# A change to a kernel

A Trainium2 kernel in raw Bass. Each change is traced through the code before it is run; then its result is given, and at the end why.

## The inputs

From the reference program:

~~~python
kernel_name = 'mk_conv_seq_d2_conv_nchw96_679cf8'
~~~

The reference program's inputs, by name, type and shape:

~~~text
x: float32 [32, 96, 56, 56]
L0_conv_conv_w: float32 [96, 1, 7, 7]
L0_conv_conv_b: float32 [96]
L0_conv_ln_g: float32 [96]
L0_conv_ln_b: float32 [96]
L0_conv_w1: float32 [96, 384]
L0_conv_b1: float32 [384]
L0_conv_w2: float32 [384, 96]
L0_conv_b2: float32 [96]
L0_conv_layer_scale: float32 [96, 1, 1]
L1_conv_conv_w: float32 [96, 1, 5, 5]
L1_conv_conv_b: float32 [96]
L1_conv_x_proj_w: float32 [14, 96]
L1_conv_dt_w: float32 [96, 6]
L1_conv_dt_b: float32 [96]
L1_conv_A_logs: float32 [96, 4]
L1_conv_Ds: float32 [96]
~~~

## The kernel

This version passes the check below. Parts that the changes do not touch are left out, as marked.

~~~python
from contextlib import ExitStack
import numpy as np
import concourse.bass as bass
from concourse import mybir
F32 = mybir.dt.float32
F32R = mybir.dt.float32r
ALU = mybir.AluOpType
ACT = mybir.ActivationFunctionType
AX_X = mybir.AxisListType.X
ds = bass.ds
IMAGES, C, H, W = 32, 96, 56, 56
L = H * W
GI = 4
GROUPS = IMAGES // GI
ROWS = 2
TOK = ROWS * W
IMG_BLK = H // ROWS
BLOCKS = GI * IMG_BLK
BLKS = 4
BT = BLKS * TOK
BANDS = L // BT
UNITS = GI * BANDS
BANK = 512
CQ = 4
QUNITS = C // CQ
TW = 4
K1, PAD1 = 7, 3
COLS1 = W + 2 * PAD1
WIN1 = ROWS * COLS1
KT1 = (ROWS + K1 - 1) // ROWS
NWIN1 = (H + 2 * PAD1) // ROWS
TURNS1 = -(-NWIN1 // TW)
SLOTS1 = 6
FF = 4 * C
FT = FF // 128
FS = 2
LN_EPS = 1e-5
CHUNK = 7
CHUNKS = BLOCKS // CHUNK
HELD = 2
K2, PAD2 = 5, 2
COLS2 = W + 2 * PAD2
WIN2 = ROWS * COLS2
KT2 = (ROWS + K2 - 1) // ROWS
NWIN2 = (H + 2 * PAD2) // ROWS
CB = 32
CBS = C // CB
TURNS2 = 2
TW2 = NWIN2 // TURNS2
SLOTS2 = 3
HALVES = 2
SLABS = 3
AHEAD = 5
ZSTEPS = 3
U_SLOTS = 3
U_AHEAD = U_SLOTS
H_SLOTS = 6
Y_LAG = 2
Z_SLOTS = 2
DA_SLOTS = 7
DA_LEAD = 5
Y_SLOTS = 2
N, R = 4, 6
EPS = 1e-9
LOG_EPS = float(np.log(np.float32(EPS)))
TILES = GI * C // 128
STEPS = TILES * N
DT0 = 2 * N * GI
ONE = DT0 + GI * R
XD = ONE + 1
assert (BANDS * STEPS) % DA_SLOTS == 0 and (BANDS * STEPS) % H_SLOTS == 0
assert TILES == CBS and GI * CB == 128
def window_copy(win, ps_stage, n):
    i, part = n // TURNS1, n % TURNS1
    a, z = part * TW, min((part + 1) * TW, NWIN1)
    return (win[:, :, i, a:z].rearrange("p c w -> p w c"),
            ps_stage[n % 2][0:WIN1, 0:(z - a) * C].rearrange("p (w c) -> p w c", c=C))
def layer0(nc, groups, x, t1, consts, x1):
    xrow = x.rearrange("b c h w -> (b c) (h w)")
    ximg = x.rearrange("b c h w -> (b c) h w")
    with ExitStack() as ctx:
        def sb(name, shape, dt=F32):
            return ctx.enter_context(nc.sbuf_tensor(name, shape, dt))
        def pb(name):
            return ctx.enter_context(nc.psum_tensor(name, [128, BANK], F32))
        def sem(name):
            return ctx.enter_context(nc.semaphore(name))
        ident = sb("ident1", [128, 128])
        w1 = sb("w1", [C, FF])
        w1_part = [sb(f"w1_{part}", [C, FF], F32R) for part in ("high", "low")]
        w2 = sb("w2", [128, FT, C])
        w2_part = [sb(f"w2_{part}", [128, FS, C], F32R) for part in ("high", "low")]
        b1 = sb("b1", [128, FT])
        b2 = sb("b2", [C, 1])
        gain = sb("gain", [C, 1])
        shift = sb("shift", [C, 1])
        scale_col = sb("scale_col", [C, 1])
        scale_row = sb("scale_row", [128, C])
        bias_row = sb("bias_row", [TOK, C])
        xpad = sb("xpad", [C, H + 2 * PAD1, COLS1])
        win = sb("win", [WIN1, C, GI, NWIN1])
        taps = [sb(f"taps1_{i}", [128, CQ, KT1, TOK]) for i in range(SLOTS1)]
        conv = sb("conv1", [TOK, BLOCKS, C])
# ... lines 104 to 167 left out
        def staged(k):
            return conv[0:C, :, :].rearrange("p b c -> p (b c)")[:, (k - 1) * L:k * L]
        BORDERS = 4
        TURNS = GI * TURNS1
        TURN = {BANDS * (i - 1) + 3 + k: i * TURNS1 + 2 * k for i in range(1, GI) for k in range(TURNS1 // 2)}
        PREPARED = 5
        last = groups - 1
        HELD_UNITS = range(UNITS - HELD, UNITS)
        @block.sync
        def _(sp):
            c = consts
            loads = [(ident[:, :], c["ident"]), (w1[:, :], c["w1"]),
                     (w2[:, :, :], c["w2"].rearrange("(t p) c -> p t c", p=128)),
                     (b1[:, :], c["b1"]),
# ... lines 182 to 187 left out
            def load_image(f, i):
                sp.dma_start(xpad[:, PAD1:PAD1 + H, PAD1:PAD1 + W],
                             ximg[ds((f * GI + i) * C, C), :, :]).then_inc(xpad_ready, 16)
            def load_taps(q):
                slot = q % SLOTS1
                sp.dma_start(taps[slot][:, :, :, :], t1[q]).then_inc(taps_ready[slot], 16)
            def load_xres(f, u):
                sp.dma_start(xres[u % 2][:, :],
                             xrow[ds((f * GI + u // BANDS) * C, C), (u % BANDS) * BT:(u % BANDS + 1) * BT]
                             ).then_inc(xres_ready[u % 2], 16)
            sp.dma_start(*loads[0]).then_inc(ident_in, 16)
            sp.wait_ge(xpad_zero, BORDERS)
            load_image(0, 0)
            for k in range(1, GI):
                sp.dma_start(staged(k), xrow[k * C:(k + 1) * C, :]).then_inc(staged_in, 16)
            load_taps(0)
            for dst, src in loads[1:]:
                sp.dma_start(dst, src).then_inc(consts_in, 16)
            for q in range(1, SLOTS1):
                load_taps(q)
            load_xres(0, 0)
            load_xres(0, 1)
            def next_image(f):
                sp.wait_ge(win_turned, f * TURNS)
                load_image(f, 0)
            def conv_taps(g, more):
                for q in range(QUNITS):
                    if more or q + SLOTS1 < QUNITS:
                        sp.wait_ge(conv_done, g * QUNITS + q + 1)
                        load_taps((q + SLOTS1) % QUNITS)
            def unit(g, u, more):
                if more and (u == 0 or u % BANDS == BANDS - 1) and (u + 1) // BANDS + 1 < GI:
                    i = (u + 1) // BANDS + 1
                    sp.wait_ge(win_turned, (g + 1) * TURNS + TURNS1 * i)
                    load_image(g + 1, i)
                sp.wait_ge(x1_done, g * UNITS + u + 1)
                sp.dma_start(x1[ds((g * GI + u // BANDS) * C, C), (u % BANDS) * BT:(u % BANDS + 1) * BT],
                             x1o[u % 2][:, :]).then_inc(x1_stored[u % 2], 16)
                if u + 2 < UNITS:
                    load_xres(g, u + 2)
                elif more:
                    load_xres(g + 1, u + 2 - UNITS)
            def group(g, after):
                for u in range(UNITS - HELD):
                    unit(g, u, True)
                if after:
                    next_image(g + 2)
                conv_taps(g + 1, after)
                for u in HELD_UNITS:
                    unit(g, u, True)
            assert last > 1
            next_image(1)
# ... lines 240 to 243 left out
            for u in range(UNITS):
                unit(last, u, False)
            for p in range(2):
                sp.wait_ge(x1_stored[p], 16 * (groups * UNITS // 2 + 1))
        @block.gpsimd
        def _(pool):
# ... lines 250 to 253 left out
            def rstd(g, c):
                pool.wait_ge(ln_var_ready, g * CHUNKS + c + 1)
                nc.gpsimd.tensor_tensor(ln_rstd[c % 2][:, :], ln_var[c % 2][:, :], minus_half[:, :],
                                        ALU.pow).then_inc(rstd_ready, 1)
            def h_low_part(g, u):
                for t in range(FS):
                    pool.wait_ge(h_high_ready, (g * UNITS + u) * FS + t + 1)
                    nc.gpsimd.tensor_tensor(h_low[u % 2][:, t, :], act_h[u % 2][:, t, :], h_high[u % 2][:, t, :],
                                            ALU.subtract).then_inc(h_low_ready[t], 1)
            def unit(g, u):
                h_low_part(g, u)
                for c, step in ln_at[u]:
                    if step == 4:
                        rstd(g, c)
            def group(g):
                for u in range(UNITS - HELD):
                    unit(g, u)
                for c, u in enumerate(HELD_UNITS):
                    unit(g, u)
                    rstd(g + 1, c)
            rstd(0, 0)
# ... lines 275 to 277 left out
            for u in range(UNITS):
                unit(last, u)
        @block.vector
        def _(dve):
# ... lines 282 to 302 left out
            def keep_windows(f, n):
                dve.wait_ge(win_turned, f * TURNS + n + 1)
                nc.vector.tensor_copy(*window_copy(win, ps_stage, n)).then_inc(win_kept_dve, 1)
            def channel_sums(g, k):
                dve.wait_ge(conv_kept, g * QUNITS + 2 * k + 2)
                nc.vector.tensor_reduce(ln_part[:, :, k], conv[:, :, 2 * k * CQ:(2 * k + 2) * CQ], AX_X,
                                        ALU.add).then_inc(ln_part_ready, 1)
            def ln(g, c, step):
# ... lines 311 to 328 left out
                elif step == 4:
                    dve.wait_ge(ln_ss_ready, n)
                    nc.vector.tensor_scalar(ln_var[k][:, :], ln_ss[k][:, :], 1.0 / C, LN_EPS, ALU.mult,
                                            ALU.add).then_inc(ln_var_ready, 1)
                else:
                    dve.wait_ge(rstd_ready, n)
                    nc.vector.tensor_tensor(blocks, blocks, ln_rstd[k][:, :].unsqueeze(2).broadcast_to(wide),
                                            ALU.mult).then_inc(ln_scaled, 1)
            def normed(g, u):
                dve.wait_ge(hn_high_ready, g * UNITS + u + 1)
                nc.vector.tensor_tensor(hn_low[u % 2][:, :], ps_back[0:C, 0:BT], hn_high[u % 2][:, :],
                                        ALU.subtract).then_inc(hn_ready, 1)
            def residual(g, u):
                dve.wait_ge(down_done, g * UNITS + u + 1)
                dve.wait_ge(xres_ready[u % 2], (g * (UNITS // 2) + u // 2 + 1) * 16)
                dve.wait_ge(x1_stored[u % 2], (g * (UNITS // 2) + u // 2 + 1) * 16)
                nc.vector.scalar_tensor_tensor(x1o[u % 2][:, :], ps_down[u % 2][0:C, 0:BT], b2[:, 0:1],
                                               xres[u % 2][:, :], ALU.add, ALU.add).then_inc(x1_done, 1)
            def keep_conv(g):
                for q in range(QUNITS):
                    dve.wait_ge(conv_done, g * QUNITS + q + 1)
                    nc.vector.tensor_tensor(
                        conv[:, :, q * CQ:(q + 1) * CQ].rearrange("p b c -> p c b"),
                        ps_stage[q % 2][0:TOK, 0:CQ * BLOCKS].rearrange("p (c b) -> p c b", c=CQ),
                        bias_row[:, q * CQ:(q + 1) * CQ].unsqueeze(2).broadcast_to([TOK, CQ, BLOCKS]),
                        ALU.add).then_inc(conv_kept, 1)
                    if q > 0 and q % 2 == 0:
                        channel_sums(g, q // 2 - 1)
                channel_sums(g, QUNITS // 2 - 1)
                dve.wait_ge(ln_part_ready, (g + 1) * (QUNITS // 2))
            def begin(g, more, held):
                a, b = HELD_UNITS
                for c, step in ((0, 0), (0, 1), (1, 0), (0, 2), (1, 1), (0, 3), (0, 4), ("windows", 0),
# ... lines 362 to 371 left out
                    elif more:
                        keep_windows(g + 1, step)
            def unit(g, u, more):
                if u + 1 < UNITS:
                    normed(g, u + 1)
# ... lines 377 to 386 left out
            def group(g, after):
                for u in range(UNITS - HELD):
                    unit(g, u, True)
                normed(g, UNITS - 1)
                residual(g, UNITS - HELD - 1)
                keep_conv(g + 1)
                begin(g + 1, after, True)
# ... lines 394 to 411 left out
        def _(act):
            def keep_windows(f, n):
                act.wait_ge(win_turned, f * TURNS + n + 1)
                nc.scalar.activation(*window_copy(win, ps_stage, n), ACT.Copy).then_inc(win_kept_act, 1)
            def square(g, c):
                act.wait_ge(ln_centred, g * CHUNKS + c + 1)
                nc.scalar.activation(sq[c % 2][:, :, :], conv[:, c * CHUNK:(c + 1) * CHUNK, :],
                                     ACT.Square).then_inc(sq_ready, 1)
            def hn_high_part(g, u):
                act.wait_ge(back_done, g * UNITS + u + 1)
                nc.scalar.activation(hn_high[u % 2][:, :], ps_back[0:C, 0:BT],
                                     ACT.Copy).then_inc(hn_high_ready, 1)
            def gelu(g, u):
                if u >= 2:
                    act.wait_ge(down_done, g * UNITS + u - 1)
                for t in range(FT):
                    act.wait_ge(up_done, (g * UNITS + u) * FT + t + 1)
                    nc.scalar.activation(act_h[u % 2][:, t, :], ps_up[t][:, 0:BT], ACT.Gelu,
                                         bias=b1[:, t:t + 1]).then_inc(gelu_done, 1)
            def h_high_part(g, u, t):
                act.wait_ge(gelu_done, (g * UNITS + u) * FT + t + 1)
                nc.scalar.activation(h_high[u % 2][:, t, :], act_h[u % 2][:, t, :], ACT.Copy).then_inc(h_high_ready, 1)
            def begin(g, more, held):
# ... lines 435 to 456 left out
                if more:
                    keep_windows(g + 1, 5)
            def unit(g, u, more):
                gelu(g, u)
                if more and u == 0:
# ... lines 462 to 471 left out
            def group(g, after):
                for u in range(UNITS - HELD):
                    unit(g, u, True)
                hn_high_part(g, UNITS - 1)
                begin(g + 1, after, True)
# ... lines 477 to 487 left out
        def _(pe):
            def turn_windows(f, first, n):
# ... lines 490 to 497 left out
                for j, w in enumerate(range(part * TW, min((part + 1) * TW, NWIN1))):
                    mm = nc.tensor.transpose(ps_stage[n % 2][0:WIN1, j * C:(j + 1) * C],
                                             pixels[:, w * WIN1:(w + 1) * WIN1], ident[0:C, 0:C])
                mm.then_inc(win_turned, 1)
            def convolve(g):
                pe.wait_ge(win_kept_dve, (g + 1) * (TURNS // 2))
                pe.wait_ge(win_kept_act, (g + 1) * (TURNS // 2))
                for q in range(QUNITS):
# ... lines 506 to 508 left out
                    for c in range(CQ):
                        for k in range(KT1):
                            mm = nc.tensor.matmul(
                                ps_stage[q % 2][0:TOK, c * BLOCKS:(c + 1) * BLOCKS],
                                taps[q % SLOTS1][0:WIN1, c, k, :],
# ... lines 514 to 516 left out
            def back(g, u):
                pe.wait_ge(ln_scaled, g * CHUNKS + (u * BLKS + BLKS - 1) // CHUNK + 1)
                if u >= 1:
                    pe.wait_ge(hn_ready, g * UNITS + u)
                for j in range(BLKS):
                    mm = nc.tensor.transpose(ps_back[0:C, j * TOK:(j + 1) * TOK],
                                             conv[:, u * BLKS + j, :], ident[0:TOK, 0:TOK])
                mm.then_inc(back_done, 1)
            def up(g, u):
                pe.wait_ge(hn_ready, g * UNITS + u + 1)
                for t in range(FT):
                    if u > 0:
                        pe.wait_ge(gelu_done, (g * UNITS + u - 1) * FT + t + 1)
                    cols = slice(t * 128, (t + 1) * 128)
                    nc.tensor.matmul(ps_up[t][:, 0:BT], w1_part[0][:, cols], hn_high[u % 2][:, :],
                                     start=True, stop=False)
                    nc.tensor.matmul(ps_up[t][:, 0:BT], w1_part[1][:, cols], hn_high[u % 2][:, :],
                                     start=False, stop=False)
                    nc.tensor.matmul(ps_up[t][:, 0:BT], w1_part[0][:, cols], hn_low[u % 2][:, :],
                                     start=False, stop=True).then_inc(up_done, 1)
            def down(g, u):
                total = ps_down[u % 2][0:C, 0:BT]
                if u >= 2:
                    pe.wait_ge(x1_done, g * UNITS + u - 1)
                for t in range(FS):
                    pe.wait_ge(h_high_ready, (g * UNITS + u) * FS + t + 1)
                    for part in range(2):
                        nc.tensor.matmul(total, w2_part[part][:, t, :], h_high[u % 2][:, t, :],
                                         start=(t == 0 and part == 0), stop=False)
                for t in range(FS, FT):
                    pe.wait_ge(gelu_done, (g * UNITS + u) * FT + t + 1)
                    nc.tensor.matmul(total, w2[:, t, :], act_h[u % 2][:, t, :], start=False, stop=False)
                for t in range(FS):
                    pe.wait_ge(h_low_ready[t], g * UNITS + u + 1)
                    mm = nc.tensor.matmul(total, w2_part[0][:, t, :], h_low[u % 2][:, t, :],
                                          start=False, stop=(t == FS - 1))
                mm.then_inc(down_done, 1)
            def begin(g, more, held):
# ... lines 555 to 569 left out
                if more:
                    for n in (4, 5):
                        turn_windows(g + 1, False, n)
            def unit(g, u, more):
                up(g, u)
                if more and u == 0:
                    for n in (6, 7):
                        turn_windows(g + 1, False, n)
                if u + 1 < UNITS:
                    back(g, u + 1)
                if more and u in TURN:
                    turn_windows(g + 1, False, TURN[u])
                    turn_windows(g + 1, False, TURN[u] + 1)
                if u > 0:
                    down(g, u - 1)
            def group(g, after):
                for u in range(UNITS - HELD):
                    unit(g, u, True)
                back(g, UNITS - 1)
                down(g, UNITS - HELD - 1)
                convolve(g + 1)
                begin(g + 1, after, True)
# ... lines 592 to 595 left out
            for t in range(FT):
                mm = nc.tensor.matmul(ps_down[0][:, t:t + 1], w1[:, t * 128:(t + 1) * 128], shift[:, 0:1],
                                      start=True, stop=True)
            mm.then_inc(shift_done, 1)
# ... lines 600 to 605 left out
            for u in range(UNITS):
                unit(last, u, False)
            down(last, UNITS - 1)
def layer1(nc, groups, x1, t2, consts, out):
    x1img = x1.rearrange("r (h w) -> r h w", h=H)
    bc = nc.dram_tensor("bc_dram", (BANDS, N, 2, GI, BT), F32, kind="Internal").ap()
    with ExitStack() as ctx:
        def sb(name, shape, dt=F32):
            return ctx.enter_context(nc.sbuf_tensor(name, shape, dt))
        def pb(name):
            return ctx.enter_context(nc.psum_tensor(name, [128, BANK], F32))
        def sem(name):
            return ctx.enter_context(nc.semaphore(name))
# ... lines 619 to 621 left out
        one_rows = sb("one_rows", [XD, 1])
        skip = sb("skip", [128, TILES, 128])
        ds_col = sb("ds_col", [128, TILES])
        conv_bias = sb("conv_bias", [128, TILES])
# ... lines 626 to 630 left out
        win = [sb(f"win2_{i}", [WIN2, CB, GI, NWIN2]) for i in range(2)]
        taps = [sb(f"taps2_{i}", [128, CQ, KT2, TOK]) for i in range(SLOTS2)]
        conv = sb("conv2", [TOK, IMG_BLK, GI * C])
        xs = sb("xs", [128, TILES, L])
        xd = sb("xd", [XD, BT])
        z_log = [sb(f"z_log{i}", [128, BT]) for i in range(Z_SLOTS)]
# ... lines 637 to 644 left out
        h_last = sb("h_last", [128, STEPS])
        y = [sb(f"y{i}", [128, BT]) for i in range(Y_SLOTS)]
        ps_front = [pb(f"ps_front{i}") for i in range(2)]
        ps_prep = [pb(f"ps_prep{i}") for i in range(2)]
        ps_q = [pb(f"ps_q{i}") for i in range(2)]
        ps_y = [pb(f"ps_y{i}") for i in range(Y_SLOTS)]
        no_q = ps_q[0][:, BT:BT + 1]
        consts_in = sem("consts2_in")
        prepared = sem("prepared2")
        slab_ready = [sem(f"slab_ready{i}") for i in range(SLABS)]
        taps_ready = [sem(f"taps2_ready{i}") for i in range(SLOTS2)]
        front_done = sem("front_done")
        front_kept = sem("front_kept")
# ... lines 658 to 678 left out
        y_added = sem("y_added")
        y_kept = sem("y_kept")
        y_stored = [sem(f"y_stored{i}") for i in range(Y_SLOTS)]
        block = ctx.enter_context(nc.Block())
        last = groups - 1
        CONSTS = 16 * 6
        BORDERS = 4
        PREPARED = 4 + TILES + 1
        S = BANDS * STEPS
        RUNS = BANDS * TILES
        KEPT = (BANDS - 1) * STEPS
        CONVS = CB // CQ
        turns = [[("turn", cb, i, p) for i in range(GI) for p in range(TURNS2)] for cb in range(CBS)]
        assert len(turns[0]) == CONVS
        units, schedule, backs = [], [[] for _ in range(S)], [[] for _ in range(S)]
        def place(step, unit):
            for piece in range(HALVES if unit[0] == "conv" else 1):
                schedule[step + piece].append((len(units), piece))
            units.append(unit)
        def place_backs(step, runs):
            for t, b in runs:
                backs[step].append(len(units))
                units.append(("back", t, b, 0))
        for k in range(CONVS):
            place(k, turns[0][k])
        for cb in range(CBS):
            for k in range(CONVS):
                if cb + 1 < CBS:
                    step = CONVS + (cb * CONVS + k) * (HALVES + 1)
                else:
                    step = CONVS + cb * CONVS * (HALVES + 1) + k * HALVES
                if step == 3 * STEPS - 1 + (STEPS - 1) % 2 - 1:
                    place_backs(step, [(0, b) for b in range(3)])
# ... lines 712 to 714 left out
                if cb + 1 < CBS:
                    place(step + HALVES, turns[cb + 1][k])
        place_backs(6 * STEPS, [(2, b) for b in range(6)] + [(0, 5), (1, 5)])
        EARLY = len(units)
        place_backs(0, [(t, BANDS - 1) for t in range(TILES)])
        FRONT = len(units)
        assert FRONT == CBS * (GI * TURNS2 + CONVS) + RUNS and max(len(pieces) for pieces in schedule) == 1
        bank = [ps_front[(i + (i >= EARLY)) % 2] for i in range(FRONT)]
        unit_step = [None] * FRONT
        for step in range(S):
            for i, piece in schedule[step]:
                if piece == 0:
                    unit_step[i] = step
        kept_at = [[] for _ in range(S)]
        for step in range(S):
            for i, piece in schedule[step]:
                if units[i][0] == "turn" or piece == HALVES - 1:
                    kept_at[step + 1].append(i)
        turn_unit = [units.index(("turn", k // GI, k % GI, TURNS2 - 1)) for k in range(CBS * GI)]
        conv_unit = [units.index(("conv", k // CONVS, k % CONVS, 0)) for k in range(QUNITS)]
        back_unit = {(t, b): units.index(("back", t, b, 0)) for t in range(TILES) for b in range(BANDS)}
        PROJECT_AT = (0, 0, 1)
        XD_AT = 2
        STORE_XD_AT = 3
        DELTA_AT = (3, 5, 7)
        Z_AT = (4, 6, 8)
        SUM_AT = (7, 9, 11)
        DXS_AT, DXS_NOW = (8, 10), 1
        LOAD_B_AT, LOAD_C_AT, LOAD_C_NOW = (6, 7, 8, 9), (10, 11), {0: 2, 1: 3}
        def z_bank(t):
            return ps_prep[(1 + t) % 2]
        def y_uses(g, r):
            k = r % Y_SLOTS
            return g * len(range(k, RUNS, Y_SLOTS)) + r // Y_SLOTS
        def next_band(g, b):
            return (g, b + 1) if b + 1 < BANDS else (g + 1, 0)
        @block.sync
        def _(sp):
            sp.dma_start(ident[:, :], consts["ident"]).then_inc(ident_in, 16)
            small = [(xproj[:, :, :], consts["xproj"]),
# ... lines 755 to 758 left out
                     (a_neg[:, :, :], consts["a_logs"])]
            def load_slab(f, first, k):
                if k >= SLABS:
                    sp.wait_ge(front_done, f * FRONT + turn_unit[k - SLABS] + 1)
                elif not first:
                    sp.wait_ge(front_done, (f - 1) * FRONT + turn_unit[k - SLABS] + 1)
                rows = slice(CB * (k % SLABS), CB * (k % SLABS) + CB)
                sp.dma_start(xpad[rows, PAD2:PAD2 + H, PAD2:PAD2 + W],
                             x1img[ds((f * GI + k % GI) * C + CB * (k // GI), CB), :, :]
                             ).then_inc(slab_ready[k % SLABS], 16)
            def load_taps(f, first, k):
                if k >= SLOTS2:
                    sp.wait_ge(front_done, f * FRONT + conv_unit[k - SLOTS2] + 1)
                elif not first:
                    sp.wait_ge(front_done, (f - 1) * FRONT + conv_unit[k - SLOTS2] + 1)
                sp.dma_start(taps[k % SLOTS2][:, :, :, :], t2[k]).then_inc(taps_ready[k % SLOTS2], 16)
            loads = [(load_slab, k, turn_unit[k] - TURNS2 + 1) for k in range(CBS * GI)]
            loads += [(load_taps, k, conv_unit[k]) for k in range(QUNITS)]
            loads.sort(key=lambda load: load[2])
            sp.wait_ge(xpad_zero, BORDERS)
            for n, (load, k, _) in enumerate(loads):
                if n == SLABS:
                    for dst, src in small:
                        sp.dma_start(dst, src).then_inc(consts_in, 16)
                load(0, True, k)
            def store(g, r):
                b, t = r // TILES, r % TILES
                sp.wait_ge(y_kept, g * RUNS + r + 2)
                sp.dma_start(out.rearrange("(i c) l -> c i l", c=C)[t * CB:(t + 1) * CB, ds(g * GI, GI),
                                                                    b * BT:(b + 1) * BT],
                             y[r % Y_SLOTS][:, :]).then_inc(y_stored[r % Y_SLOTS], 16)
            def store_xd(f, b):
                sp.wait_ge(xd_ready, f * BANDS + b + 1)
                sp.dma_start(bc[b].rearrange("n k m l -> (n k m) l"), xd[0:DT0, :]).then_inc(xd_stored, 16)
            def row(b, which, n):
                return bc[b, n, which].partition_broadcast(CB)
            def load_b(f, b, n, first=False):
                if first:
                    sp.wait_ge(xd_stored, 16)
                else:
                    sp.wait_ge(u_done, f * S + b * STEPS - N + n + 1)
                sp.dma_start(b_rows[n][:, :], row(b, 0, n)).then_inc(b_in[n], 16)
            def load_c(f, b, n, first=False):
                if not first:
                    sp.wait_ge(hc_done, f * S + b * STEPS - N + n + 1)
                sp.dma_start(c_rows[n][:, :], row(b, 1, n)).then_inc(c_in[n], 16)
            def first_slabs(f):
                for load, k, _ in loads[:SLABS]:
                    load(f, False, k)
            def group(g, ahead, first=False):
                todo = loads[SLABS:] if ahead else []
                for s in range(S):
                    b, j = s // STEPS, s % STEPS
                    f, fb = next_band(g, b)
                    if ahead == 2 and s == S - 2 * STEPS:
                        first_slabs(g + 2)
                    while todo and unit_step[todo[0][2]] <= s + AHEAD:
                        load, k, _ = todo.pop(0)
                        load(g + 1, False, k)
                    if ahead or b + 1 < BANDS:
                        if j == STORE_XD_AT:
                            store_xd(f, fb)
                        if j in LOAD_B_AT:
                            load_b(f, fb, LOAD_B_AT.index(j))
                        if j in LOAD_C_AT:
                            load_c(f, fb, LOAD_C_AT.index(j))
                    if j in LOAD_C_NOW and not (first and b == 0):
                        load_c(g, b, LOAD_C_NOW[j])
                    if s >= N + Y_LAG + 1 and (s - N - Y_LAG - 1) % N == 0:
                        store(g, (s - N - Y_LAG - 1) // N)
                store(g, RUNS - 1)
            assert last > 1
            first_slabs(1)
            store_xd(0, 0)
            for n in range(N):
                load_b(0, 0, n, True)
            for n in range(N):
                load_c(0, 0, n, True)
            group(0, 2, True)
            with sp.Fori(1, last - 1) as g:
                group(g, 2)
            group(last - 1, 1)
            group(last, 0)
            for k in range(Y_SLOTS):
                sp.wait_ge(y_stored[k], (groups * len(range(k, RUNS, Y_SLOTS)) + 1) * 16)
        @block.gpsimd
        def _(pool):
            nc.gpsimd.memset(zeros[:, :], 0.0).then_inc(prepared, 1)
            nc.gpsimd.memset(q_first[:, :], float(np.float32(1) / np.float32(EPS))).then_inc(prepared, 1)
            nc.gpsimd.memset(log_eps[:, 0:1], -LOG_EPS).then_inc(prepared, 1)
            for k in range(Y_SLOTS):
                pool.sem_inc(y_stored[k], 16)
            pool.sem_inc(y_kept, 1)
            pool.sem_inc(h_done, 1)
            pool.sem_inc(gated, 1)
            pool.sem_inc(y_added, H_SLOTS)
            pool.wait_ge(prepared, PREPARED)
            def times_x(f, b, t, first=False):
                pool.wait_ge(delta_ready, f * RUNS + b * TILES + t + 1)
                if not first:
                    pool.wait_ge(u_done, (f * BANDS + b - 1) * STEPS + (t + 1) * N)
                nc.gpsimd.tensor_tensor(dxs[:, t, :], delta[:, t, :], xs[:, t, b * BT:(b + 1) * BT],
                                        ALU.mult).then_inc(dxs_ready, 1)
            def times_b(g, s, first=False):
                b, t, n = s // STEPS, s % STEPS // N, s % N
                if t == 0:
                    pool.wait_ge(b_in[n], (g * BANDS + b + 1) * 16)
                if n == 0:
                    pool.wait_ge(dxs_ready, g * RUNS + s // N + 1)
                if not first:
                    pool.wait_ge(gated, g * S + s - U_SLOTS + 2)
                nc.gpsimd.tensor_tensor(u[s % U_SLOTS][:, :], dxs[:, t, :], b_rows[n][:, :],
                                        ALU.mult).then_inc(u_done, 1)
            def times_c(g, s):
                b, t, n = s // STEPS, s % STEPS // N, s % N
                if t == 0:
                    pool.wait_ge(c_in[n], (g * BANDS + b + 1) * 16)
                pool.wait_ge(h_done, g * S + s + 2)
                if b + 1 < BANDS:
                    nc.gpsimd.tensor_tensor(h_last[:, s % STEPS:s % STEPS + 1], h[s % H_SLOTS][:, BT - 1:BT],
                                            zeros[:, 0:1], ALU.add).then_inc(h_kept, 1)
                    pool.wait_ge(h_kept, g * KEPT + s + 1)
                nc.gpsimd.tensor_tensor(h[s % H_SLOTS][:, :], h[s % H_SLOTS][:, :], c_rows[n][:, :],
                                        ALU.mult).then_inc(hc_done, 1)
            def group(g, more, first=False):
                for s in range(S):
                    b, j = s // STEPS, s % STEPS
                    f, fb = next_band(g, b)
                    prepare = more or b + 1 < BANDS
                    if s > 0:
                        times_c(g, s - 1)
                    if prepare and j in DXS_AT:
                        times_x(f, fb, DXS_AT.index(j))
                    if j == DXS_NOW:
                        times_x(g, b, TILES - 1, b == 0 and first)
                    if prepare and j + U_AHEAD == STEPS - N:
                        pool.wait_ge(xd_stored, (f * BANDS + fb + 1) * 16)
                    if s + U_AHEAD < S:
                        times_b(g, s + U_AHEAD)
                    elif more:
                        times_b(g + 1, s + U_AHEAD - S)
                times_c(g, S - 1)
# ... lines 901 to 909 left out
        def _(dve):
# ... lines 911 to 915 left out
            for t in range(TILES):
                nc.vector.tensor_scalar(skip[:, t, :], ident[:, :], ds_col[:, t:t + 1], None,
                                        ALU.mult).then_inc(prepared, 1)
            dve.wait_ge(a_ready, 1)
            nc.vector.tensor_scalar(a_neg[:, :, :], a_neg[:, :, :], -1.0, None, ALU.mult).then_inc(prepared, 1)
            def sum_delta(f, b, t, first=False):
                n = f * RUNS + b * TILES + t + 1
                dve.wait_ge(z_step, n * ZSTEPS)
                if not first:
                    dve.wait_ge(d_a_ready, (f * BANDS + b - 1) * STEPS + (t + 1) * N)
                    dve.wait_ge(dxs_ready, n - TILES)
                nc.vector.scalar_tensor_tensor(delta[:, t, :], z_bank(t)[:, 0:BT], 0.0, z_log[t % Z_SLOTS][:, :],
                                               ALU.max, ALU.add).then_inc(delta_ready, 1)
            def scan_q(g, s):
                b, j = s // STEPS, s % STEPS
                dve.wait_ge(d_a_ready, g * S + s + 1)
                dve.wait_ge(h_done, g * S + max(s, 1))
                if s > 1:
                    dve.wait_ge(q_kept, g * KEPT + min(s - 1, KEPT))
                first = q_first[:, 0:1] if b == 0 else q_last[:, j:j + 1]
                nc.vector.tensor_tensor_scan(ps_q[s % 2][:, 0:BT], d_a[s % DA_SLOTS][:, :],
                                             no_q.broadcast_to([128, BT]), first,
                                             ALU.mult, ALU.add).then_inc(q_done, 1)
            def keep_q(g, s):
                b, j = s // STEPS, s % STEPS
                if b + 1 < BANDS:
                    dve.wait_ge(q_done, g * S + s + 1)
                    nc.vector.tensor_copy(q_last[:, j:j + 1], ps_q[s % 2][:, BT - 1:BT]).then_inc(q_kept, 1)
            def gate(g, s):
                b = s // STEPS
                dve.wait_ge(q_done, g * S + s + 1)
                if b + 1 < BANDS:
                    dve.wait_ge(q_kept, g * KEPT + s + 1)
                dve.wait_ge(u_done, g * S + s + 1)
                nc.vector.scalar_tensor_tensor(ps_q[s % 2][:, 0:BT], ps_q[s % 2][:, 0:BT], 1.0, u[s % U_SLOTS][:, :],
                                               ALU.min, ALU.mult).then_inc(gated, 1)
            def scan_h(g, s):
                b, j = s // STEPS, s % STEPS
                dve.wait_ge(gated, g * S + s + 2)
                dve.wait_ge(y_added, g * S + s + 1)
                first = zeros[:, 0:1]
                if b > 0:
                    dve.wait_ge(h_kept, g * KEPT + s - STEPS + 1)
                    first = h_last[:, j:j + 1]
                nc.vector.tensor_tensor_scan(h[s % H_SLOTS][:, :], d_a[s % DA_SLOTS][:, :], ps_q[s % 2][:, 0:BT], first,
                                             ALU.mult, ALU.add).then_inc(h_done, 1)
            def group(g, more):
                scan_q(g, 0)
                for s in range(S):
                    b, j = s // STEPS, s % STEPS
                    f, fb = next_band(g, b)
                    keep_q(g, s)
                    gate(g, s)
                    if (more or b + 1 < BANDS) and j in SUM_AT:
                        sum_delta(f, fb, SUM_AT.index(j))
                    if s + 1 < S:
                        scan_q(g, s + 1)
                    scan_h(g, s)
# ... lines 974 to 980 left out
        def _(act):
            def keep_front(f, i):
                kind, cb, k, p = units[i]
                act.wait_ge(front_done, f * FRONT + i + 1)
                if kind == "turn":
                    src = bank[i][0:WIN2, 0:TW2 * CB].rearrange("p (w c) -> p w c", c=CB)
                    dst = win[cb % 2][:, :, k, p * TW2:(p + 1) * TW2].rearrange("p c w -> p w c")
                else:
                    src = bank[i][0:TOK, 0:CQ * BLOCKS].rearrange("p (c i b) -> p c i b", c=CQ, i=GI)
                    dst = conv[:, :, cb * 128:(cb + 1) * 128].rearrange("p b (c i) -> p c i b",
                                                                        i=GI)[:, k * CQ:(k + 1) * CQ, :, :]
                nc.scalar.activation(dst, src, ACT.Copy).then_inc(front_kept, 1)
            def silus(f, burst):
                act.preload_act_table_set("silu_and_others")
                for i in burst:
                    _, t, b, _ = units[i]
                    act.wait_ge(front_done, f * FRONT + i + 1)
                    nc.scalar.activation(xs[:, t, b * BT:(b + 1) * BT], bank[i][:, 0:BT], ACT.Silu,
                                         bias=conv_bias[:, t:t + 1]).then_inc(front_kept, 1)
                act.preload_act_table_set("natural_log_exp_and_others")
            def keep_xd(f, b, first=False):
                act.wait_ge(xd_done, f * BANDS + b + 1)
                if not first:
                    act.wait_ge(z_done, (f * BANDS + b) * TILES)
                    act.wait_ge(xd_stored, (f * BANDS + b) * 16)
                nc.scalar.activation(xd[:, :], ps_prep[0][0:XD, 0:BT], ACT.Identity,
                                     bias=one_rows[:, 0:1]).then_inc(xd_ready, 1)
            def softplus(f, b, t, late, first=False):
                n = (f * RUNS + b * TILES + t) * ZSTEPS
                z = z_log[t % Z_SLOTS][:, :]
                if late:
                    act.wait_ge(z_step, n + 2)
                    nc.scalar.activation(z, z, ACT.Ln, bias=1.0).then_inc(z_step, 1)
                    return
                act.wait_ge(z_done, f * RUNS + b * TILES + t + 1)
                if t >= Z_SLOTS:
                    act.wait_ge(delta_ready, f * RUNS + b * TILES + t - Z_SLOTS + 1)
                elif not first:
                    act.wait_ge(delta_ready, f * RUNS + b * TILES)
                nc.scalar.activation(z, z_bank(t)[:, 0:BT], ACT.Abs).then_inc(z_step, 1)
                act.wait_ge(z_step, n + 1)
                nc.scalar.activation(z, z, ACT.Exp, scale=-1.0).then_inc(z_step, 1)
            def clip_a(g, s, first=False):
                b, t, n = s % S // STEPS, s % STEPS // N, s % N
                if n == 0:
                    act.wait_ge(delta_ready, g * RUNS + s // N + 1)
                if not first:
                    act.wait_ge(h_done, g * S + s - DA_SLOTS + 2)
                nc.scalar.activation(d_a[s % DA_SLOTS][:, :], delta[:, t, :], ACT.Relu, bias=log_eps[:, 0:1],
                                     scale=a_neg[:, t, n:n + 1]).then_inc(clipped, 1)
            def exp_a(g, s):
                act.wait_ge(clipped, g * S + s + 1)
                nc.scalar.activation(d_a[s % DA_SLOTS][:, :], d_a[s % DA_SLOTS][:, :], ACT.Exp,
                                     bias=LOG_EPS).then_inc(d_a_ready, 1)
            def keep_y(g, r):
                act.wait_ge(y_added, g * S + (r + 1) * N + H_SLOTS)
                act.wait_ge(y_stored[r % Y_SLOTS], (y_uses(g, r) + 1) * 16)
                nc.scalar.activation(y[r % Y_SLOTS][:, :], ps_y[r % Y_SLOTS][:, 0:BT], ACT.Copy).then_inc(y_kept, 1)
            def group(g, more):
                for s in range(S):
                    b, j = s // STEPS, s % STEPS
                    f, fb = next_band(g, b)
                    ahead = s + DA_LEAD
                    if more or ahead < S:
                        clip_a(g, ahead)
                    if more:
                        for i in kept_at[s]:
                            keep_front(g + 1, i)
                    if s >= N + Y_LAG and (s - N - Y_LAG) % N == 0:
                        keep_y(g, (s - N - Y_LAG) // N)
                    if more or ahead < S:
                        exp_a(g, ahead)
                    if more or b + 1 < BANDS:
                        if j == XD_AT:
                            keep_xd(f, fb)
                        if j - 1 in Z_AT:
                            softplus(f, fb, Z_AT.index(j - 1), True)
                        if j in Z_AT:
                            softplus(f, fb, Z_AT.index(j), False)
                    if s == 0:
                        silus(g, backs[0])
                    elif more and backs[s]:
                        silus(g + 1, backs[s])
                keep_y(g, RUNS - 1)
            act.preload_act_table_set("natural_log_exp_and_others")
            act.wait_ge(consts_in, CONSTS)
# ... lines 1067 to 1084 left out
            group(last, False)
        @block.tensor
        def _(pe):
            def front_waits(f, i, first=False):
                kind, cb, k, p = units[i]
                need = i if i == EARLY else i - 1
                if kind == "turn":
                    slab = cb * GI + k
                    pe.wait_ge(slab_ready[slab % SLABS], (f * (CBS * GI // SLABS) + slab // SLABS + 1) * 16)
                elif kind == "conv":
                    n = cb * CONVS + k
                    pe.wait_ge(taps_ready[n % SLOTS2], (f * (QUNITS // SLOTS2) + n // SLOTS2 + 1) * 16)
                    need = max(need, units.index(("turn", cb, GI - 1, TURNS2 - 1)) + 1)
                else:
                    need = max(need, units.index(("conv", cb, CONVS - 1, 0)) + 1)
                if need > 0 or not first:
                    pe.wait_ge(front_kept, f * FRONT + need)
            def front(i, piece):
                kind, cb, k, p = units[i]
                if kind == "turn":
                    slab = cb * GI + k
                    rows = slice(CB * (slab % SLABS), CB * (slab % SLABS) + CB)
                    pixels = xpad[rows, :, :].rearrange("p r w -> p (r w)")
                    for w in range(TW2):
                        mm = nc.tensor.transpose(bank[i][0:WIN2, w * CB:(w + 1) * CB],
                                                 pixels[:, (p * TW2 + w) * WIN2:(p * TW2 + w + 1) * WIN2],
                                                 ident[rows, rows])
                else:
                    n = cb * (CB // CQ) + k
                    for c in range(piece * CQ // HALVES, (piece + 1) * CQ // HALVES):
                        for w in range(KT2):
                            mm = nc.tensor.matmul(
                                bank[i][0:TOK, c * BLOCKS:(c + 1) * BLOCKS],
                                taps[n % SLOTS2][0:WIN2, c, w, :],
                                win[cb % 2][:, k * CQ + c, :, w:w + IMG_BLK],
                                start=(w == 0), stop=(w == KT2 - 1))
                if kind == "turn" or piece == HALVES - 1:
                    mm.then_inc(front_done, 1)
            def back(f, i):
                _, t, b, _ = units[i]
                front_waits(f, i)
                for j in range(BLKS):
                    mm = nc.tensor.transpose(bank[i][:, j * TOK:(j + 1) * TOK],
                                             conv[:, b * BLKS + j, t * 128:(t + 1) * 128], ident[0:TOK, 0:TOK])
                mm.then_inc(front_done, 1)
            def project(f, b, t, first=False):
                pe.wait_ge(front_kept, f * FRONT + back_unit[t, b] + 1)
                if t == 0 and not first:
                    pe.wait_ge(delta_ready, f * RUNS + (b - 1) * TILES + 2)
                mm = nc.tensor.matmul(ps_prep[0][0:XD, 0:BT], xproj[:, t, :], xs[:, t, b * BT:(b + 1) * BT],
                                      start=(t == 0), stop=(t == TILES - 1))
                if t == TILES - 1:
                    mm.then_inc(xd_done, 1)
            def delta_rows(f, b, t, first=False):
                if t == 0:
                    pe.wait_ge(xd_ready, f * BANDS + b + 1)
                    if not first:
                        pe.wait_ge(delta_ready, f * RUNS + b * TILES)
                if t == 2:
                    pe.wait_ge(delta_ready, f * RUNS + b * TILES + 1)
                z = z_bank(t)
                nc.tensor.matmul(z[:, 0:BT], dtw[:, t, :], xd[:, :],
                                 start=True, stop=True).then_inc(z_done, 1)
            def add_y(g, s):
                b, t, n = s // STEPS, s % STEPS // N, s % N
                r = b * TILES + t
                total = ps_y[r % Y_SLOTS][:, 0:BT]
                if n == 0:
                    pe.wait_ge(y_kept, g * RUNS + max(r - Y_SLOTS + 1, 0) + 1)
                    nc.tensor.matmul(total, skip[:, t, :], xs[:, t, b * BT:(b + 1) * BT],
                                     start=True, stop=False)
                pe.wait_ge(hc_done, g * S + s + 1)
                nc.tensor.matmul(total, ident[:, :], h[s % H_SLOTS][:, :],
                                 start=False, stop=(n == N - 1)).then_inc(y_added, 1)
            def group(g, more):
                for s in range(S):
                    b, j = s // STEPS, s % STEPS
                    f, fb = next_band(g, b)
                    starts = [i for i, piece in schedule[s] if piece == 0] if more else []
                    burst = backs[s] if more or s == 0 else []
                    if not burst:
                        for i in starts:
                            front_waits(g + 1, i)
                    if s >= Y_LAG:
                        add_y(g, s - Y_LAG)
                    if burst:
                        for i in burst:
                            back(g if s == 0 else g + 1, i)
                        for i in starts:
                            front_waits(g + 1, i)
                    pieces = schedule[s] if more else []
                    if s >= Y_LAG:
                        for i, piece in pieces:
                            front(i, piece)
                    if more or b + 1 < BANDS:
                        for t in range(TILES):
                            if j == PROJECT_AT[t]:
                                project(f, fb, t)
                        if j in DELTA_AT:
                            delta_rows(f, fb, DELTA_AT.index(j))
                    if s < Y_LAG:
                        for i, piece in pieces:
                            front(i, piece)
                for s in range(S - Y_LAG, S):
                    add_y(g, s)
            pe.wait_ge(ident_in, 16)
            for i in range(EARLY):
                if units[i][0] == "back":
                    back(0, i)
                else:
                    front_waits(0, i, True)
                    for piece in range(HALVES if units[i][0] == "conv" else 1):
                        front(i, piece)
            pe.wait_ge(prepared, PREPARED)
            for t in range(TILES):
                project(0, 0, t, True)
            for t in range(TILES):
                delta_rows(0, 0, t, True)
            if last:
                with pe.Fori(0, last) as g:
                    group(g, True)
            group(last, False)
def banded(w, k):
    cols = W + k - 1
    kt = (ROWS + k - 1) // ROWS
    t = np.zeros((C, kt * ROWS, cols, ROWS, W), np.float32)
    for o in range(ROWS):
        for j in range(W):
            t[:, o:o + k, j:j + k, o, j] = w
    t = t.reshape(QUNITS, CQ, kt, ROWS * cols, TOK).transpose(0, 3, 1, 2, 4)
    return np.pad(t, ((0, 0), (0, 128 - ROWS * cols), (0, 0), (0, 0), (0, 0)))
def lay_out(i):
    channel, image = np.divmod(np.arange(128), GI)
    def rows(a):
        a = a.reshape((TILES, CB) + a.shape[1:]).swapaxes(0, 1)
        return np.ascontiguousarray(np.repeat(a, GI, axis=0))
    xproj = np.zeros((128, TILES, XD), np.float32)
    dtw = np.zeros((XD, TILES, 128), np.float32)
# ... lines 1223 to 1225 left out
    for t in range(TILES):
        for p in range(128):
# ... lines 1228 to 1234 left out
            dtw[ONE, t, p] = i["L1_conv_dt_b"][c]
    return {
        "x": i["x"], "t1": banded(i["L0_conv_conv_w"][:, 0], K1), "ident": np.eye(128, dtype=np.float32),
        "w1": i["L0_conv_w1"], "w2": i["L0_conv_w2"], "b1": np.ascontiguousarray(i["L0_conv_b1"].reshape(FT, 128).T), "b2": i["L0_conv_b2"],
# ... lines 1239 to 1245 left out
def program(nc, groups, a, out):
    x1 = nc.dram_tensor("x1_dram", (IMAGES * C, L), F32, kind="Internal").ap()
    layer0(nc, groups, a["x"], a["t1"], a, x1)
    layer1(nc, groups, x1, a["t2"], a, out)
def kernel(**inputs):
    import concourse.bacc as bacc
    from concourse.bass_utils import run_bass_kernel_spmd
    nc = bacc.Bacc("TRN2", target_bir_lowering=False, num_devices=1)
    arrays = {name: np.ascontiguousarray(a) for name, a in lay_out({k: np.asarray(v) for k, v in inputs.items()}).items()}
    a = {name: nc.dram_tensor(f"in_{name}_dram", v.shape, mybir.dt.from_np(v.dtype), kind="ExternalInput").ap()
         for name, v in arrays.items()}
    out = nc.dram_tensor("out_dram", (IMAGES * C, L), F32, kind="ExternalOutput").ap()
    program(nc, GROUPS, a, out)
    r = run_bass_kernel_spmd(nc, [{f"in_{name}_dram": v for name, v in arrays.items()}], core_ids=[0])
    return r.results[0]["out_dram"].reshape(IMAGES, C, H, W)
~~~

## The check

Each version is built for the chip and then run in the instruction-level simulator with its race detector on. The run must end, and the outputs must be finite and agree with the reference within bounds. A version can fail by a data race, a semaphore race, a deadlock, NaN or inf, wrong values, a read of memory that it has not written, or a refusal by the build. The simulator fills memory that was never written with NaN and refuses most reads of bytes that still belong to an earlier tile. The race detector takes semaphore waits and drains, with what follows from them, as order. Queue order serves between TensorE's matmuls and transposes, except in the row-tile case below; on another engine it does not order a compute instruction's write after an earlier compute instruction's read, whatever the distance. It also counts as data races, when nothing orders them, two engines on one PSUM bank and 32-partition quadrant, reads included; two matmuls from different row tiles of one tiling mode into one bank and quadrant; and two Pool instructions in which different Q7 cores both read or both write the same 16 partitions, the cores being counted from each operand's start partition. A wait on an engine's compute instruction covers its earlier compute instructions. Most reads of SBUF or PSUM bytes last written under another tensor's name are refused, padding included.

## Change 1, to the kernel above

~~~diff
--- before.py
+++ after.py
@@ -55,7 +55,7 @@
 U_SLOTS = 3
 U_AHEAD = U_SLOTS
 H_SLOTS = 6
-Y_LAG = 2
+Y_LAG = 3
 Z_SLOTS = 2
 DA_SLOTS = 7
 DA_LEAD = 5
@@ -805,16 +805,18 @@
             def first_slabs(f):
                 for load, k, _ in loads[:SLABS]:
                     load(f, False, k)
+            def begin_at(load, k, unit):
+                last_use = {load_slab: turn_unit, load_taps: conv_unit}[load]
+                slots, pieces = {load_slab: (SLABS, 1), load_taps: (SLOTS2, HALVES)}[load]
+                free = unit_step[last_use[k - slots]] + pieces + 1 if k >= slots else 0
+                return max(unit_step[unit] - AHEAD, free)
             def group(g, ahead, first=False):
-                todo = loads[SLABS:] if ahead else []
+                todo = sorted(loads[SLABS:], key=lambda load: begin_at(*load)) if ahead else []
                 for s in range(S):
                     b, j = s // STEPS, s % STEPS
                     f, fb = next_band(g, b)
                     if ahead == 2 and s == S - 2 * STEPS:
                         first_slabs(g + 2)
-                    while todo and unit_step[todo[0][2]] <= s + AHEAD:
-                        load, k, _ = todo.pop(0)
-                        load(g + 1, False, k)
                     if ahead or b + 1 < BANDS:
                         if j == STORE_XD_AT:
                             store_xd(f, fb)
@@ -826,6 +828,9 @@
                         load_c(g, b, LOAD_C_NOW[j])
                     if s >= N + Y_LAG + 1 and (s - N - Y_LAG - 1) % N == 0:
                         store(g, (s - N - Y_LAG - 1) // N)
+                    while todo and begin_at(*todo[0]) <= s:
+                        load, k, _ = todo.pop(0)
+                        load(g + 1, False, k)
                 store(g, RUNS - 1)
             assert last > 1
             first_slabs(1)
@@ -1145,14 +1150,14 @@
                 z = z_bank(t)
                 nc.tensor.matmul(z[:, 0:BT], dtw[:, t, :], xd[:, :],
                                  start=True, stop=True).then_inc(z_done, 1)
+            def skip_y(g, r):
+                b, t = r // TILES, r % TILES
+                pe.wait_ge(y_kept, g * RUNS + max(r - Y_SLOTS + 1, 0) + 1)
+                nc.tensor.matmul(ps_y[r % Y_SLOTS][:, 0:BT], skip[:, t, :], xs[:, t, b * BT:(b + 1) * BT],
+                                 start=True, stop=False)
             def add_y(g, s):
-                b, t, n = s // STEPS, s % STEPS // N, s % N
-                r = b * TILES + t
-                total = ps_y[r % Y_SLOTS][:, 0:BT]
-                if n == 0:
-                    pe.wait_ge(y_kept, g * RUNS + max(r - Y_SLOTS + 1, 0) + 1)
-                    nc.tensor.matmul(total, skip[:, t, :], xs[:, t, b * BT:(b + 1) * BT],
-                                     start=True, stop=False)
+                n = s % N
+                total = ps_y[s // N % Y_SLOTS][:, 0:BT]
                 pe.wait_ge(hc_done, g * S + s + 1)
                 nc.tensor.matmul(total, ident[:, :], h[s % H_SLOTS][:, :],
                                  start=False, stop=(n == N - 1)).then_inc(y_added, 1)
@@ -1167,6 +1172,8 @@
                             front_waits(g + 1, i)
                     if s >= Y_LAG:
                         add_y(g, s - Y_LAG)
+                    if s % N == Y_LAG - 1:
+                        skip_y(g, s // N)
                     if burst:
                         for i in burst:
                             back(g if s == 0 else g + 1, i)
~~~

### Trace

1. The hunks in order.
 - `Y_LAG = 2` becomes 3. It feeds `store` (sync), `keep_y` (ACT) and `add_y` (PE) in layer1, and touches y_kept, y_stored, y_added, the `y` slots and the `ps_y` banks.
 - `begin_at` is new, and `todo` is sorted by it. This affects the order of `load_slab` and `load_taps` on sync.
 - The old `while todo` before the xd and row transfers is removed.
 - The new `while todo` sits after `store`.
 - `skip_y` is split out of `add_y`, with the y_kept wait and the skip matmul into `ps_y[r % Y_SLOTS]`.
 - `skip_y` is called when `s % N == Y_LAG - 1`, after `add_y`.

2. Constants: GI=4, BANDS=7, N=4, TILES=3, so STEPS=12, S=84 and RUNS=21. Also Y_SLOTS=2, H_SLOTS=6, CONVS=8, QUNITS=24 and groups=8.

3. PE with lag 3. `if s >= Y_LAG: add_y(g, s - Y_LAG)` covers s=3..83 with indices 0..80, and the tail `range(S - Y_LAG, S)` gives 81, 82, 83. All 84 steps are added once. Reuse of `h`: `scan_h(g, s)` waits `y_added >= g*S + s + 1` with a seed of 6, so it needs add_y(s-6), issued at PE step s-3. The add needs hc_done for s-6, which Pool issues at its step s-5. No later step is needed, so this lag fits in six slots.

4. Does `skip_y` come once per run, before the run's first add? Calls are at s=2, 6, ..., 82, giving r=0..20. At s=6, add_y(3) closes run 0 and then skip_y(1) opens bank 1; add_y(4) follows at s=7. At s=82, skip_y(20) follows add_y(79), and add_y(80) comes at s=83. Each start=True matmul therefore precedes its four adds, and the two runs use different tensors `ps_y[0]` and `ps_y[1]`.

5. Is the bank free when skip_y writes it? The wait is `y_kept >= g * RUNS + max(r - Y_SLOTS + 1, 0) + 1`. For r=2 that is 2, which with the seed of 1 means keep_y(0) has read bank 0. For r=0 in group 1 it is 22, so all 21 keeps of group 0. The bank is covered. ACT's keep_y(r-2) sits at ACT step 4r-1 and PE waits at step 4r+2, so this wait makes no cycle by itself.

6. Does skip_y read `xs` that is being replaced? Tile 0, bands 0 to 2 are rewritten for the next group from `place_backs(step, ...)` at 3*12-1+1-1 = 35. Run 6 (b=2, t=0) is read at s=26. At step 72, `(2, 5)` is run 17, read at 70. SiLU waits for front_done of a PE instruction issued after those reads. Placements in lines 712 to 714 are left out and are not judged.

7. ACT `keep_y`: `if s >= N + Y_LAG and (s - N - Y_LAG) % N == 0` is now s=7, 11, ..., 83, giving r = 0..19 (76 / 4 = 19 at s=83). The tail `keep_y(g, RUNS - 1)` gives r=20. All 21 are present.

8. Sync `store`: `if s >= N + Y_LAG + 1 and (s - N - Y_LAG - 1) % N == 0`. With lag 3 the offset is 8: s=8 gives r=0, s=12 gives r=1, s=44 gives r=9, and s=80 gives r=18. The next would be s=84, outside `range(S)`. The tail is only `store(g, RUNS - 1)`, which is r=20. Is r=19 stored anywhere? With lag 2 the offset was 7, so s=83 gave r=19. No changed line adds another store. Run 19 is dropped in every group.

9. Effect on counts. Run 19 uses slot 1. Slot 1 should get `len(range(1, 21, 2))` = 10 stores a group (r=1, 3, ..., 19) but now gets 9. `y_stored[1]` is seeded with 16 by Pool and holds at most 16 + 144 = 160 after group 0. Slot 0 gets all 11 (r=0, 2, ..., 20).

10. Within group 0 nothing waits on the missing one: keep_y(0, 19) needs `(y_uses + 1) * 16` = (0 + 9 + 1) * 16 = 160, which the seed and r=1..17 supply. The later `store(0, 20)` waits y_kept 22, supplied by the ACT keeps.

11. Group 1. keep_y(1, 0): y_uses = 11, needs 192 on slot 0; the seed plus 11 stores is 192, so it passes. keep_y(1, 1): y_uses = 10 + 0, needs 11 * 16 = 176 on slot 1, which stands at 160. The only increments left are further slot 1 stores. The next is store(1, 1) at sync step 12, which waits `y_kept >= 21 + 1 + 2` = 24. y_kept is then 1 + 21 + 1 = 23, and the 24th increment is keep_y(1, 1) itself. ACT waits on sync and sync waits on ACT.

12. Could the ACT queue go round? keep_y stands in ACT's program before later `exp_a` and `clip_a`, and the wait stops that queue. DVE then runs out of d_a, and Pool and PE follow. No other line increments y_stored. The cycle holds on any schedule.

13. The loader, briefly. Could it fail earlier, in group 0? `free` is the last use's step plus pieces plus 1. Taps k=3 replaces conv unit 0 at step 8: free = 8+2+1 = 11. Conv 3 starts at 17, so begin = max(12, 11) = 12. Taps k=23: conv at 8+48+14 = 70, begin = max(65, 64+3) = 67, before its use. Slab 11: first turn at 52, free = 37+2 = 39, begin 47. That is before `first_slabs` at s=60, whose waits concern the last turns of group g+1, at steps up to 55. The `None` entries of `unit_step` belong to units from EARLY on, which no load names.

14. Does reordering break a slot's semaphore order? Within one slot both terms of begin_at rise with k, so loads of a slot keep their order, and each still carries its front_done wait in `load_slab` or `load_taps`. No race is seen there.

15. Weighing. The skip split, the lag on PE and ACT, and the loader order close on their waits. The store condition loses r=19, and the first consequence is the stop of ACT and sync at run 1 of group 1, before any output could be compared. The missing output rows would be wrong values only if the run ended, and it does not. The forecast is a hang in layer1.

Verdict before the run: it deadlocks (chance of passing: 2 in 100).

### Result

The version deadlocked.

~~~text
DeadlockException: Deadlock detected!
simulate(): machine quiescent with 6 timeline(s) still parked — deadlock:
  Core 0: ACT waits for SP, SP waits for ACT.
  The program has branches, so an instruction said to be still to come may never run.
  Core 0: ACT is stuck at I-16721 (Activation, kernel.py:1043): y_stored1 (Sem185) is 160 and must be >= 176. SP I-10123 (DMACopy, kernel.py:787) would add 16, but comes 1 instruction after I-21409, where SP is stuck; 26 more instructions would add to it.
  Core 0: SP is stuck at I-21409 (FusedRegOps, just before kernel.py:787): y_kept (Sem183) is 23 and must be >= 24. ACT I-16656 (Activation, kernel.py:1043) adds 1 on each pass of its loop, and ACT is stuck in that loop at I-16721; 41 more instructions would add to it.
  Core 0: DVE is stuck at I-13731 (EventSemaphore, just before kernel.py:941): d_a_ready (Sem164) is 100 and must be >= 101. ACT I-16505 (Activation, kernel.py:1038) adds 1 on each pass of its loop, and ACT is stuck in that loop at I-16721; 162 more instructions would add to it.
  Core 0: PE is stuck at I-19653 (RegisterAlu, just before kernel.py:1162): front_kept (Sem154) is 148 and must be >= 149. ACT I-16512 (Activation, kernel.py:1003) adds 1 on each pass of its loop, and ACT is stuck in that loop at I-16721; 71 more instructions would add to it.
  Core 0: PL is stuck at I-11902 (EventSemaphore, just before kernel.py:883): c_in3 (Sem173) is 128 and must be >= 144. SP I-10031 (DMACopy, kernel.py:804) adds 16 on each pass of its loop, and SP is stuck in that loop at I-21409; 20 more instructions would add to it.
~~~

## Trying a fix

Steps 8, 9 and 11 of the trace hold the fault: `y_stored1` at 160 against 176 and `y_kept` at 23 against 24 come from run 19, which no `store` covers at `Y_LAG = 3`. The tail must store every run that the loop leaves, 19 and 20; `keep_y` and `add_y` are complete.

~~~diff
--- before.py
+++ after.py
@@ -832,5 +832,6 @@
                         load, k, _ = todo.pop(0)
                         load(g + 1, False, k)
-                store(g, RUNS - 1)
+                for r in range((S - Y_LAG - 2) // N, RUNS):
+                    store(g, r)
             assert last > 1
             first_slabs(1)
~~~

The tail's range starts at (84 - 3 - 2) // 4 = 19, right after the loop's last run 18, so slots 0 and 1 get 11 and 10 stores a group, as `y_uses` and the final waits count. `store(g, 19)` needs only `keep_y` at ACT step 83, and its own slot's previous store lies behind it. The remaining risk is a fault in the new load order that the hang hid, or one against the left-out placements; both look unlikely. Chance of passing: 91 in 100.

The patched version passed the check.

The run confirms that storing runs 19 and 20 in the tail ends the hang with right outputs; the patched version was not run on a chip. The patch cures the fault, adds no order beyond the missing store's own wait, and gives up no part of the change. The loader order and the skip split passed only together with it. ACT's tail `keep_y(g, RUNS - 1)` is complete at lag 3, but would drop run 19 at lag 4.

## Why change 1 failed

The rule is that a loop and its tail must together issue each periodic call once per group. `store` first runs at step N + `Y_LAG` + 1 and then every N steps. At `Y_LAG = 2` its last trip, s=83, gave run 19, so a tail holding run 20 alone was enough; that fit protected the old kernel. By the code's semaphore arithmetic a chip would hang too (not run).

The trace in hindsight. The forecast was right, by the true cause. Steps 8 to 11 decided it.

Step 12's "No other line increments y_stored" is too absolute: Pool's `pool.sem_inc(y_stored[k], 16)` also does, once, already counted in step 9.

Step 13's "begin 47" is likely 48: the load names `turn_unit[k] - TURNS2 + 1`, which is likely the conv unit at step 53, not the turn at 52. The conv placement is in left-out lines, on which step 13 rests. The conclusion there does not change. Its remark that the `None` entries of `unit_step` belong to units from `EARLY` on is also wrong: `place_backs` adds to `backs` and not to `schedule`, so the back units placed before `EARLY` are `None` too, and the loader works because no load names a back unit.

Step 6 left the hidden placements open. The patched version keeps the loader order and the skip split, so the simulator shows no fault in them.

To carry over. When a lag constant that shifts a loop's periodic calls is changed, recount the last trip of every loop using it and check that each loop's tail issues all the calls pushed past the end, since semaphore totals per group depend on them.
